# Transformer block: two grouped-query attention layers, each with top-2 LoRA-expert feed-forward

A Trainium2 kernel in Tile, and a series of changes to it. Each change is traced through the code, then its result is given.

For `x` of shape (8, 256, 512), so that `NT` is 2 and `NC` is 4, each batch element is a `block` generator that runs attention and feed-forward twice and yields between stages, 26 yields to a layer. A driver interleaves two blocks, the first nine steps ahead, so that one block's matmuls fill the other's gaps. Attention writes rotated query and key heads and the values into zero- or one-filled pads, puts each row's negated score maximum into a spare `q_pad` column, and transposes again so that the second score matmul subtracts it; the ones in `v_pad` give the softmax sum. ScalarE takes the exponentials and most copies out of PSUM, VectorE does the rotation products, maxima and most of the normalisation, and GpSimd adds the rotation products and fills pads and masks. Pools recycle slots per tag, and Tile orders every reader and writer from the order of the code.

## The inputs

The reference program's inputs, by name, type and shape:

~~~text
L0_attn_a_x: float32 [8, 256, 512]
L0_attn_a_w_qkv: float32 [512, 768]
L0_attn_a_w_o: float32 [512, 512]
L0_attn_b_wq: float32 [512, 512]
L0_attn_b_wk: float32 [512, 128]
L0_attn_b_wv: float32 [512, 128]
L0_attn_b_wo: float32 [512, 512]
L0_ffn_gate_w: float32 [8, 512]
L0_ffn_base_w: float32 [512, 512]
L0_ffn_base_b: float32 [512]
L0_ffn_lora_A: float32 [8, 16, 512]
L0_ffn_lora_B: float32 [8, 512, 16]
~~~

## The kernel

This version passes the check below.

~~~python
from contextlib import ExitStack
import concourse.bass as bass
import concourse.tile as tile
from concourse import mybir
from concourse.masks import make_identity
from concourse._compat import with_exitstack
F32 = mybir.dt.float32
U32 = mybir.dt.uint32
AF = mybir.ActivationFunctionType
ALU = mybir.AluOpType
AX = mybir.AxisListType
P = 128
HD = 16
NH = 32
NKV = 8
QK = (NH + NKV) * HD
NE = 8
R = 16
MASKED = -3.0e38
@with_exitstack
def hybrid_block_kernel(
    ctx: ExitStack,
    tc: tile.TileContext,
    x: bass.AP,
    wqkv_a: bass.AP,
    wo_a: bass.AP,
    wq_b: bass.AP,
    wk_b: bass.AP,
    wv_b: bass.AP,
    wo_b: bass.AP,
    gate_t: bass.AP,
    base_t: bass.AP,
    base_b: bass.AP,
    lora_a_t: bass.AP,
    lora_b: bass.AP,
    cos2: bass.AP,
    sin2: bass.AP,
    out: bass.AP,
):
    nc = tc.nc
    B, S, D = x.shape
    NT = S // P
    NC = D // P
    KV0 = NH * HD
    NQKV = KV0 + 2 * NKV * HD
    const = ctx.enter_context(tc.tile_pool(name="const", bufs=1))
    xp = ctx.enter_context(tc.tile_pool(name="xp", bufs=12))
    work = ctx.enter_context(tc.tile_pool(name="work", bufs=2))
    prob = ctx.enter_context(tc.tile_pool(name="prob", bufs=16))
    small = ctx.enter_context(tc.tile_pool(name="small", bufs=4))
    psw = ctx.enter_context(tc.tile_pool(name="psw", bufs=1, space=bass.MemoryType.PSUM))
    psn = ctx.enter_context(tc.tile_pool(name="psn", bufs=6, space=bass.MemoryType.PSUM))
    def load_x(b):
        tiles = []
        for t in range(NT):
            xt = xp.tile([P, D], F32, tag="x", name=f"x_{b}_{t}")
            nc.sync.dma_start(xt, x[b, t * P : (t + 1) * P, :])
            tiles.append(xt)
        return tiles
    x_in = {0: load_x(0)}
    def chunked(w):
        return w.rearrange("(c p) n -> p c n", p=P)
    wqkv_a_sb = const.tile([P, NC, NQKV], F32, name="wqkv_a_sb")
    nc.scalar.dma_start(wqkv_a_sb[:, 0:2, :], chunked(wqkv_a)[:, 0:2, :])
    nc.scalar.dma_start(wqkv_a_sb[:, 2:4, :], chunked(wqkv_a)[:, 2:4, :])
    cos_sb = const.tile([P, NT, HD], F32, name="cos_sb")
    nc.sync.dma_start(cos_sb, cos2.rearrange("(t p) d -> p t d", p=P))
    sin_sb = const.tile([P, NT, HD // 2, 2], F32, name="sin_sb")
    nc.sync.dma_start(
        sin_sb.rearrange("p t e o -> p t (e o)"), sin2.rearrange("(t p) d -> p t d", p=P)
    )
    wo_a_sb = const.tile([P, NC, D], F32, name="wo_a_sb")
    nc.sync.dma_start(wo_a_sb, chunked(wo_a))
    x_in[1] = load_x(1)
    gl_sb = const.tile([P, NC, NE + NE * R], F32, name="gl_sb")
    nc.sync.dma_start(gl_sb[:, :, 0:NE], chunked(gate_t))
    nc.sync.dma_start(gl_sb[:, :, NE:], chunked(lora_a_t))
    base_sb = const.tile([P, NC, D], F32, name="base_sb")
    nc.scalar.dma_start(base_sb, chunked(base_t))
    lora_b_sb = const.tile([P, D], F32, name="lora_b_sb")
    nc.sync.dma_start(lora_b_sb, lora_b)
    bias_sb = const.tile([P, D], F32, name="bias_sb")
    nc.sync.dma_start(bias_sb, base_b.partition_broadcast(P))
    wqkv_b_sb = const.tile([P, NC, NQKV], F32, name="wqkv_b_sb")
    nc.scalar.dma_start(wqkv_b_sb[:, :, 0:KV0], chunked(wq_b))
    nc.sync.dma_start(wqkv_b_sb[:, :, KV0:QK], chunked(wk_b))
    nc.sync.dma_start(wqkv_b_sb[:, :, QK:], chunked(wv_b))
    wo_b_sb = const.tile([P, NC, D], F32, name="wo_b_sb")
    nc.scalar.dma_start(wo_b_sb, chunked(wo_b))
    ident = const.tile([P, P], F32, name="ident")
    make_identity(nc, ident)
    neg_half = const.tile([P, 1], F32, name="neg_half")
    nc.gpsimd.memset(neg_half, -0.5)
    mask_sb = const.tile([P, P], F32, name="mask_sb")
    nc.gpsimd.memset(mask_sb, 0.0)
    nc.gpsimd.affine_select(
        out=mask_sb, in_=mask_sb, compare_op=ALU.is_ge, fill=MASKED, base=0,
        pattern=[[-1, P]], channel_multiplier=1,
    )
    expert = const.tile([P, NE], F32, name="expert")
    nc.gpsimd.iota(
        expert, pattern=[[1, NE]], base=0, channel_multiplier=0,
        allow_small_or_imprecise_dtypes=True,
    )
    q_pad, k_pad, v_pad = [], [], []
    for n in range(2 * NT):
        qp = const.tile([P, 2, 4, 4, 32], F32, name=f"q_pad{n}")
        nc.gpsimd.memset(qp, 0.0)
        q_pad.append(qp)
        kp = const.tile([P, 2, 4, 32], F32, name=f"k_pad{n}")
        nc.gpsimd.memset(kp, 0.0)
        nc.gpsimd.memset(kp[:, :, :, HD : HD + 1], 1.0)
        k_pad.append(kp)
        vp = const.tile([P, NKV, 32], F32, name=f"v_pad{n}")
        nc.gpsimd.memset(vp, 1.0)
        v_pad.append(vp)
    def transposed(src, n, tag, evict, bufs=2):
        dst = work.tile([P, n, P], F32, tag=tag, name=tag, bufs=bufs)
        for c0 in range(0, n, 4):
            m = min(4, n - c0)
            ps = psn.tile([P, 512], F32, tag="n", name="ps_t")
            for c in range(m):
                nc.tensor.transpose(
                    ps[:, c * P : (c + 1) * P], src[:, (c0 + c) * P : (c0 + c + 1) * P], ident
                )
            evict(
                dst[:, c0 : c0 + m, :].rearrange("p c t -> p (c t)"), ps[:, 0 : m * P]
            )
        return dst
    def layernorm_t(xt):
        stats = small.tile([P, 6], F32, tag="stats", name="stats")
        nc.vector.bn_stats(stats, xt)
        mv = small.tile([P, 2], F32, tag="mv", name="mv")
        nc.vector.bn_aggr(mv, stats)
        veps = small.tile([P, 1], F32, tag="veps", name="veps")
        nc.vector.tensor_scalar_add(veps, mv[:, 1:2], 1e-5)
        rstd = small.tile([P, 1], F32, tag="rstd", name="rstd")
        nc.gpsimd.tensor_tensor(rstd, veps, neg_half, ALU.pow)
        xn = work.tile([P, D], F32, tag="xn", name="xn")
        nc.vector.tensor_scalar(xn, xt, mv[:, 0:1], rstd, ALU.subtract, ALU.mult)
        return transposed(xn, NC, "xnT", nc.scalar.copy)
    def attention(slot, xs, wqkv_sb, wo_sb, res):
        qTs, kT = [], work.tile([P, 2, NT, P], F32, tag="kT", name="kT")
        for t in range(NT):
            qp, kp, vp = q_pad[slot * NT + t], k_pad[slot * NT + t], v_pad[slot * NT + t]
            xnT = layernorm_t(xs[t])
            yield
            ps = psw.tile([P, 1024], F32, tag="w", name="ps_qkv")
            for lo, hi in ((0, KV0), (KV0, NQKV)):
                for c in range(NC):
                    nc.tensor.matmul(
                        ps[:, lo:hi], xnT[:, c, :], wqkv_sb[:, c, lo:hi],
                        start=(c == 0), stop=(c == NC - 1),
                    )
            qk = ps[:, 0:QK].rearrange("p (h e o) -> p h e o", e=HD // 2, o=2)
            nhk = NH + NKV
            t1 = work.tile([P, nhk, HD], F32, tag="t1", name="t1")
            nc.vector.tensor_tensor(
                t1, ps[:, 0:QK].rearrange("p (h d) -> p h d", d=HD),
                cos_sb[:, t : t + 1, :].to_broadcast([P, nhk, HD]), ALU.mult,
            )
            t2 = work.tile([P, nhk, HD // 2, 2], F32, tag="t2", name="t2")
            for o in range(2):
                nc.vector.tensor_tensor(
                    t2[:, :, :, o], qk[:, :, :, 1 - o],
                    sin_sb[:, t : t + 1, :, o].to_broadcast([P, nhk, HD // 2]), ALU.mult,
                )
            nc.scalar.copy(
                vp[:, :, 0:HD], ps[:, QK:NQKV].rearrange("p (g d) -> p g d", d=HD)
            )
            t2f = t2.rearrange("p h e o -> p h (e o)")
            nc.gpsimd.tensor_tensor(
                qp[:, :, :, :, 0:HD].rearrange("p s j i d -> p i (s j) d"),
                t1[:, 0:NH, :].rearrange("p (i n) d -> p i n d", i=4),
                t2f[:, 0:NH, :].rearrange("p (i n) d -> p i n d", i=4), ALU.add,
            )
            nc.gpsimd.tensor_tensor(
                kp[:, :, :, 0:HD].rearrange("p s i d -> p i s d"),
                t1[:, NH:, :].rearrange("p (i s) d -> p i s d", i=4),
                t2f[:, NH:, :].rearrange("p (i s) d -> p i s d", i=4), ALU.add,
            )
            qf = qp.rearrange("p s j i d -> p (s j i d)")
            ps_k = psn.tile([P, 512], F32, tag="n", name="ps_k")
            for s in range(2):
                nc.tensor.transpose(
                    ps_k[:, s * P : (s + 1) * P], kp[:, s].rearrange("p i d -> p (i d)"), ident
                )
            nc.scalar.copy(kT[:, :, t, :], ps_k[:, 0 : 2 * P].rearrange("p (s k) -> p s k", s=2))
            qT1 = transposed(qf, 8, "qT1", nc.scalar.copy)
            yield
            nj = 4 // (t + 1)
            keys = (t + 1) * P
            for s in range(2):
                for j0 in range(0, 4, nj):
                    sc = [psn.tile([P, 512], F32, tag="n", name="ps_s1") for _ in range(4)]
                    scv = [z.rearrange("p (j k) -> p j k", j=nj) for z in sc]
                    for j in range(nj):
                        for i in range(4):
                            lo = 32 * i
                            nc.tensor.matmul(
                                scv[i][:, j, :],
                                qT1[lo : lo + HD, s * 4 + j0 + j, :],
                                kT[lo : lo + HD, s, 0 : t + 1, :].rearrange("p t k -> p (t k)"),
                                start=True, stop=True,
                            )
                    for i in range(4):
                        diag = scv[i][:, :, keys - P : keys]
                        nc.vector.tensor_tensor(
                            diag, diag, mask_sb.unsqueeze(1).to_broadcast([P, nj, P]), ALU.add
                        )
                        nc.vector.tensor_reduce(
                            qp[:, s, j0 : j0 + nj, i, HD], scv[i], AX.X, ALU.max, negate=True
                        )
                yield
            qTs.append(transposed(qf, 8, "qT2", nc.vector.tensor_copy, bufs=2 * NT))
            yield
        for t in range(NT):
            on = work.tile([P, D], F32, tag="on", name="on")
            for s in range(2):
                pr = {}
                for k in range(t + 1):
                    sc = [psn.tile([P, 512], F32, tag="n", name="ps_s2") for _ in range(4)]
                    for i in range(4):
                        lo = 32 * i
                        nc.tensor.matmul(
                            sc[i],
                            kT[lo : lo + HD + 1, s, k, :],
                            qTs[t][lo : lo + HD + 1, 4 * s : 4 * s + 4, :].rearrange("p j q -> p (j q)"),
                            start=True, stop=True,
                        )
                    for i in range(4):
                        pt = prob.tile([P, 4, P], F32, tag="pt", name="pt")
                        nc.scalar.activation(
                            pt, sc[i].rearrange("p (j q) -> p j q", j=4), AF.Exp, scale=0.25
                        )
                        if k == t:
                            nc.gpsimd.affine_select(
                                out=pt, in_=pt, compare_op=ALU.is_ge, fill=0.0, base=0,
                                pattern=[[0, 4], [1, P]], channel_multiplier=-1,
                            )
                        pr[k, i] = pt
                yield
                pv = psn.tile([P, 512], F32, tag="n", name="ps_pv")
                for k in range(t + 1):
                    for i in range(4):
                        nc.tensor.matmul(
                            pv[32 * i : 32 * i + 32, :],
                            v_pad[slot * NT + k][:, 2 * i + s, :],
                            pr[k, i].rearrange("p j q -> p (j q)"),
                            start=(k == 0), stop=(k == t),
                        )
                oT = work.tile([P, 512], F32, tag="oT", name="oT")
                nc.vector.tensor_copy(oT, pv)
                ps_o = psn.tile([P, 512], F32, tag="n", name="ps_o")
                for j in range(4):
                    nc.tensor.transpose(
                        ps_o[:, j * P : (j + 1) * P], oT[:, j * P : (j + 1) * P], ident
                    )
                ov = ps_o.rearrange("p (j i d) -> p j i d", j=4, i=4)
                rec = small.tile([P, 4, 4], F32, tag="rec", name="rec")
                nc.vector.reciprocal(rec, ov[:, :, :, HD])
                for i in range(4):
                    h0 = (8 * i + 4 * s) * HD
                    nc.vector.tensor_tensor(
                        on[:, h0 : h0 + 4 * HD].rearrange("p (j d) -> p j d", j=4),
                        ov[:, :, i, 0:HD],
                        rec[:, :, i : i + 1].to_broadcast([P, 4, HD]), ALU.mult,
                    )
                yield
            onT = transposed(on, NC, "onT", nc.scalar.copy)
            po = psn.tile([P, 512], F32, tag="n", name="ps_wo")
            for c in range(NC):
                nc.tensor.matmul(
                    po, onT[:, c, :], wo_sb[:, c, :], start=(c == 0), stop=(c == NC - 1)
                )
            xo = xp.tile([P, D], F32, tag="x", name="x_attn")
            nc.vector.tensor_tensor(xo, po, xs[t], ALU.add)
            res.append(xo)
            yield
    def ffn(xs, res):
        for t in range(NT):
            yT = layernorm_t(xs[t])
            yield
            pg = psn.tile([P, 512], F32, tag="n", name="ps_gl")
            for c in range(NC):
                nc.tensor.matmul(
                    pg[:, 0 : NE + NE * R], yT[:, c, :], gl_sb[:, c, :],
                    start=(c == 0), stop=(c == NC - 1),
                )
            pb = psn.tile([P, 512], F32, tag="n", name="ps_base")
            for c in range(NC):
                nc.tensor.matmul(pb, yT[:, c, :], base_sb[:, c, :], start=(c == 0), stop=False)
            xb = work.tile([P, D], F32, tag="xb", name="xb")
            nc.gpsimd.tensor_tensor(xb, xs[t], bias_sb, ALU.add)
            gl = work.tile([P, NE + NE * R], F32, tag="gl", name="gl")
            nc.scalar.copy(gl, pg[:, 0 : NE + NE * R])
            top = small.tile([P, 8], F32, tag="top", name="top")
            nc.vector.max(top, gl[:, 0:NE])
            idx = small.tile([P, 8], U32, tag="idx", name="idx")
            nc.vector.max_index(idx, top, gl[:, 0:NE])
            idf = small.tile([P, 2], F32, tag="idf", name="idf")
            nc.vector.tensor_copy(idf, idx[:, 0:2])
            w = small.tile([P, 4], F32, tag="w", name="w")
            nc.scalar.activation(w[:, 0:1], top[:, 0:1], AF.Exp, bias=top[:, 1:2], scale=-1.0)
            nc.vector.tensor_scalar(w[:, 1:2], w[:, 0:1], 1.0, 0.5, ALU.add, ALU.mult)
            nc.vector.reciprocal(w[:, 2:3], w[:, 1:2])
            nc.vector.tensor_tensor(w[:, 3:4], w[:, 0:1], w[:, 2:3], ALU.mult)
            wf = small.tile([P, 2, NE], F32, tag="wf", name="wf")
            for n in range(2):
                nc.vector.tensor_scalar(
                    wf[:, n, :], expert, idf[:, n : n + 1], w[:, 2 + n : 3 + n],
                    ALU.is_equal, ALU.mult,
                )
            we = small.tile([P, NE], F32, tag="we", name="we")
            nc.vector.tensor_tensor(we, wf[:, 0, :], wf[:, 1, :], ALU.add)
            lw = work.tile([P, NE, R], F32, tag="lw", name="lw")
            nc.vector.tensor_tensor(
                lw, gl[:, NE:].rearrange("p (e r) -> p e r", r=R),
                we.unsqueeze(2).to_broadcast([P, NE, R]), ALU.mult,
            )
            yield
            lwT = transposed(lw.rearrange("p e r -> p (e r)"), 1, "lwT", nc.scalar.copy)
            nc.tensor.matmul(pb, lwT[:, 0, :], lora_b_sb, start=False, stop=True)
            xo = xp.tile([P, D], F32, tag="x", name="x_ffn")
            nc.vector.tensor_tensor(xo, pb, xb, ALU.add)
            res.append(xo)
            yield
    def block(b):
        slot = b % 2
        xs = x_in.pop(b) if b in x_in else load_x(b)
        for n, (wqkv_sb, wo_sb) in enumerate(((wqkv_a_sb, wo_a_sb), (wqkv_b_sb, wo_b_sb))):
            res = []
            yield from attention(slot, xs, wqkv_sb, wo_sb, res)
            xs, res = res, []
            yield from ffn(xs, res)
            xs = res
        for t in range(NT):
            nc.sync.dma_start(out[b, t * P : (t + 1) * P, :], xs[t])
    waiting = [block(b) for b in range(B)]
    lead = next(z for z in [waiting.pop(0)])
    for _ in range(9):
        next(lead)
    live = [lead, waiting.pop(0)]
    while live:
        for z in list(live):
            try:
                next(z)
            except StopIteration:
                live.remove(z)
                if waiting:
                    live.append(waiting.pop(0))
def _rope_tables(seq):
    import numpy as np
    inv = 1.0 / np.power(np.float32(10000.0), np.arange(0, HD, 2, dtype=np.float32) / np.float32(HD))
    ang = np.arange(seq, dtype=np.float32)[:, None] * inv.astype(np.float32)[None, :]
    ang = ang.astype(np.float64)
    c, s = np.cos(ang), np.sin(ang)
    cos2 = np.stack([c, c], axis=-1).reshape(seq, HD).astype(np.float32)
    sin2 = np.stack([-s, s], axis=-1).reshape(seq, HD).astype(np.float32)
    return cos2, sin2
def kernel(**inputs):
    import numpy as np
    import concourse.bacc as bacc
    from concourse.bass_utils import run_bass_kernel_spmd
    a = {k: np.asarray(v) for k, v in inputs.items()}
    x = a["L0_attn_a_x"]
    D = x.shape[2]
    cos2, sin2 = _rope_tables(x.shape[1])
    ins = {
        "x": x,
        "wqkv_a": a["L0_attn_a_w_qkv"],
        "wo_a": a["L0_attn_a_w_o"],
        "wq_b": a["L0_attn_b_wq"],
        "wk_b": a["L0_attn_b_wk"],
        "wv_b": a["L0_attn_b_wv"],
        "wo_b": a["L0_attn_b_wo"],
        "gate_t": a["L0_ffn_gate_w"].T,
        "base_t": a["L0_ffn_base_w"].T,
        "base_b": a["L0_ffn_base_b"],
        "lora_a_t": a["L0_ffn_lora_A"].reshape(NE * R, D).T,
        "lora_b": a["L0_ffn_lora_B"].transpose(0, 2, 1).reshape(NE * R, D),
        "cos2": cos2,
        "sin2": sin2,
    }
    nc = bacc.Bacc("TRN2", target_bir_lowering=False, num_devices=1)
    arrays, args = {}, []
    for name, v in ins.items():
        v = np.ascontiguousarray(v)
        arrays[f"in_{name}"] = v
        args.append(
            nc.dram_tensor(f"in_{name}", v.shape, mybir.dt.from_np(v.dtype), kind="ExternalInput").ap()
        )
    args.append(nc.dram_tensor("out_0", x.shape, F32, kind="ExternalOutput").ap())
    with tile.TileContext(nc) as tc:
        hybrid_block_kernel(tc, *args)
    r = run_bass_kernel_spmd(nc, [arrays], core_ids=[0])
    return r.results[0]["out_0"]
~~~

## The check

Each version is built for the chip and then run in the instruction-level simulator with its race detector on. The run must end, and the outputs must be finite and agree with the reference within bounds. A version can fail by a data race (a PSUM bank conflict among them), a semaphore race, a deadlock, NaN or inf, wrong values, a read of memory that it has not written, or a refusal by the build. The simulator fills memory that was never written with NaN and refuses most reads of bytes that still belong to an earlier tile. Tile gives a tile its slot at its first write; tiles of one tag take their slots in the order in which the code first writes them, while other ready work may be reordered; a deadlock over slots is found when the kernel is built.

## Change 1, to the kernel above

~~~diff
--- before.py
+++ after.py
@@ -17,6 +17,8 @@
 NE = 8
 R = 16
 MASKED = -3.0e38
+LEAD = 9
+NSLOT = 3
 @with_exitstack
 def hybrid_block_kernel(
     ctx: ExitStack,
@@ -46,7 +48,7 @@
     const = ctx.enter_context(tc.tile_pool(name="const", bufs=1))
     xp = ctx.enter_context(tc.tile_pool(name="xp", bufs=12))
     work = ctx.enter_context(tc.tile_pool(name="work", bufs=2))
-    prob = ctx.enter_context(tc.tile_pool(name="prob", bufs=16))
+    prob = ctx.enter_context(tc.tile_pool(name="prob", bufs=12))
     small = ctx.enter_context(tc.tile_pool(name="small", bufs=4))
     psw = ctx.enter_context(tc.tile_pool(name="psw", bufs=1, space=bass.MemoryType.PSUM))
     psn = ctx.enter_context(tc.tile_pool(name="psn", bufs=6, space=bass.MemoryType.PSUM))
@@ -103,7 +105,7 @@
         allow_small_or_imprecise_dtypes=True,
     )
     q_pad, k_pad, v_pad = [], [], []
-    for n in range(2 * NT):
+    for n in range(NSLOT * NT):
         qp = const.tile([P, 2, 4, 4, 32], F32, name=f"q_pad{n}")
         nc.gpsimd.memset(qp, 0.0)
         q_pad.append(qp)
@@ -140,7 +142,7 @@
         nc.vector.tensor_scalar(xn, xt, mv[:, 0:1], rstd, ALU.subtract, ALU.mult)
         return transposed(xn, NC, "xnT", nc.scalar.copy)
     def attention(slot, xs, wqkv_sb, wo_sb, res):
-        qTs, kT = [], work.tile([P, 2, NT, P], F32, tag="kT", name="kT")
+        qTs, kT = [], work.tile([P, 2, NT, P], F32, tag="kT", name="kT", bufs=NSLOT)
         for t in range(NT):
             qp, kp, vp = q_pad[slot * NT + t], k_pad[slot * NT + t], v_pad[slot * NT + t]
             xnT = layernorm_t(xs[t])
@@ -212,7 +214,7 @@
                             qp[:, s, j0 : j0 + nj, i, HD], scv[i], AX.X, ALU.max, negate=True
                         )
                 yield
-            qTs.append(transposed(qf, 8, "qT2", nc.vector.tensor_copy, bufs=2 * NT))
+            qTs.append(transposed(qf, 8, "qT2", nc.vector.tensor_copy, bufs=NSLOT * NT))
             yield
         for t in range(NT):
             on = work.tile([P, D], F32, tag="on", name="on")
@@ -326,7 +328,7 @@
             res.append(xo)
             yield
     def block(b):
-        slot = b % 2
+        slot = b % NSLOT
         xs = x_in.pop(b) if b in x_in else load_x(b)
         for n, (wqkv_sb, wo_sb) in enumerate(((wqkv_a_sb, wo_a_sb), (wqkv_b_sb, wo_b_sb))):
             res = []
@@ -337,18 +339,17 @@
         for t in range(NT):
             nc.sync.dma_start(out[b, t * P : (t + 1) * P, :], xs[t])
     waiting = [block(b) for b in range(B)]
-    lead = next(z for z in [waiting.pop(0)])
-    for _ in range(9):
-        next(lead)
-    live = [lead, waiting.pop(0)]
-    while live:
+    live, step = [], 0
+    while live or waiting:
+        if waiting and len(live) < NSLOT and step >= 0:
+            live.append(waiting.pop(0))
+            step = -LEAD
+        step += 1
         for z in list(live):
             try:
                 next(z)
             except StopIteration:
                 live.remove(z)
-                if waiting:
-                    live.append(waiting.pop(0))
 def _rope_tables(seq):
     import numpy as np
     inv = 1.0 / np.power(np.float32(10000.0), np.arange(0, HD, 2, dtype=np.float32) / np.float32(HD))
~~~

The change keeps up to three `block` generators live, started at `LEAD` spacing, gives each its own pads, `kT` and `qT2` buffers through `NSLOT`, and cuts `prob` to 12 buffers. Two things are to be checked: whether the 12 `pt` slots suffice for all tiles held across a `yield`, and whether all the SBUF pools together still fit in a partition.

A (t, s) group writes 4·(t+1) `pt` tiles, yields, and reads them in the `pv` matmuls of the next step. A layer has 26 yields, and tiles are held at the 11th and 13th (4 each) and the 16th and 18th (8 each). Blocks enter in rounds 1, 10 and 19. In round 37 block 0 writes 4 for its second layer while block 2 stands at its 18th yield with 8 and block 1 holds none. That overlap of 12 is the largest, and 12 slots cover it.

Per partition, `const` holds 55.4375 KiB of weights, tables and masks plus six pad sets of 4 + 1 + 1 KiB, 91.4375 in all. `xp` takes 12 × 2 = 24. `work` takes 24 for `qT2`, 8 for `qT1`, 6 for `kT`, 10 for `t1` and `t2`, 24 for six 2 KiB pairs and 3.0625 for the rest, 75.0625.

These make 190.5 KiB. The Trainium skill's SBUF page leaves about 208 KiB usable, and `prob` with 12 × 2 = 24 KiB would reach 214.5. The build cannot place `prob`.

Verdict: the build refuses it.

Result: the version was refused by the build.

~~~text
ValueError: Not enough space for pool "prob" with 24 kb per partition, max_allocated=0 in MemoryType.SB. There was 17.34375 kb per partition left
  Pool allocated at kernel.py:51
  line 396, in kernel: hybrid_block_kernel(tc, *args)
~~~

## Change 2, to the kernel above

~~~diff
--- before.py
+++ after.py
@@ -17,6 +17,8 @@
 NE = 8
 R = 16
 MASKED = -3.0e38
+LEAD = 9
+NSLOT = 3
 @with_exitstack
 def hybrid_block_kernel(
     ctx: ExitStack,
@@ -103,17 +105,19 @@
         allow_small_or_imprecise_dtypes=True,
     )
     q_pad, k_pad, v_pad = [], [], []
-    for n in range(2 * NT):
-        qp = const.tile([P, 2, 4, 4, 32], F32, name=f"q_pad{n}")
-        nc.gpsimd.memset(qp, 0.0)
-        q_pad.append(qp)
-        kp = const.tile([P, 2, 4, 32], F32, name=f"k_pad{n}")
-        nc.gpsimd.memset(kp, 0.0)
-        nc.gpsimd.memset(kp[:, :, :, HD : HD + 1], 1.0)
-        k_pad.append(kp)
-        vp = const.tile([P, NKV, 32], F32, name=f"v_pad{n}")
-        nc.gpsimd.memset(vp, 1.0)
-        v_pad.append(vp)
+    def make_pads(engine):
+        for _ in range(NT):
+            n = len(q_pad)
+            qp = const.tile([P, 2, 4, 4, 32], F32, name=f"q_pad{n}")
+            engine.memset(qp, 0.0)
+            q_pad.append(qp)
+            kp = const.tile([P, 2, 4, 32], F32, name=f"k_pad{n}")
+            engine.memset(kp, 0.0)
+            engine.memset(kp[:, :, :, HD : HD + 1], 1.0)
+            k_pad.append(kp)
+            vp = const.tile([P, NKV, 32], F32, name=f"v_pad{n}")
+            engine.memset(vp, 1.0)
+            v_pad.append(vp)
     def transposed(src, n, tag, evict, bufs=2):
         dst = work.tile([P, n, P], F32, tag=tag, name=tag, bufs=bufs)
         for c0 in range(0, n, 4):
@@ -140,7 +144,7 @@
         nc.vector.tensor_scalar(xn, xt, mv[:, 0:1], rstd, ALU.subtract, ALU.mult)
         return transposed(xn, NC, "xnT", nc.scalar.copy)
     def attention(slot, xs, wqkv_sb, wo_sb, res):
-        qTs, kT = [], work.tile([P, 2, NT, P], F32, tag="kT", name="kT")
+        qTs, kT = [], work.tile([P, 2, NT, P], F32, tag="kT", name="kT", bufs=NSLOT)
         for t in range(NT):
             qp, kp, vp = q_pad[slot * NT + t], k_pad[slot * NT + t], v_pad[slot * NT + t]
             xnT = layernorm_t(xs[t])
@@ -154,12 +158,12 @@
                     )
             qk = ps[:, 0:QK].rearrange("p (h e o) -> p h e o", e=HD // 2, o=2)
             nhk = NH + NKV
-            t1 = work.tile([P, nhk, HD], F32, tag="t1", name="t1")
+            t1 = work.tile([P, nhk, HD], F32, tag="t1", name="t1", bufs=1)
             nc.vector.tensor_tensor(
                 t1, ps[:, 0:QK].rearrange("p (h d) -> p h d", d=HD),
                 cos_sb[:, t : t + 1, :].to_broadcast([P, nhk, HD]), ALU.mult,
             )
-            t2 = work.tile([P, nhk, HD // 2, 2], F32, tag="t2", name="t2")
+            t2 = work.tile([P, nhk, HD // 2, 2], F32, tag="t2", name="t2", bufs=1)
             for o in range(2):
                 nc.vector.tensor_tensor(
                     t2[:, :, :, o], qk[:, :, :, 1 - o],
@@ -212,7 +216,7 @@
                             qp[:, s, j0 : j0 + nj, i, HD], scv[i], AX.X, ALU.max, negate=True
                         )
                 yield
-            qTs.append(transposed(qf, 8, "qT2", nc.vector.tensor_copy, bufs=2 * NT))
+            qTs.append(transposed(qf, 8, "qT2", nc.vector.tensor_copy, bufs=NSLOT * NT))
             yield
         for t in range(NT):
             on = work.tile([P, D], F32, tag="on", name="on")
@@ -326,8 +330,12 @@
             res.append(xo)
             yield
     def block(b):
-        slot = b % 2
-        xs = x_in.pop(b) if b in x_in else load_x(b)
+        slot = b % NSLOT
+        if b < NSLOT:
+            make_pads(nc.vector if b == 0 else nc.gpsimd)
+        xs = x_in.pop(b)
+        if b + 1 < B and b + 1 not in x_in:
+            x_in[b + 1] = load_x(b + 1)
         for n, (wqkv_sb, wo_sb) in enumerate(((wqkv_a_sb, wo_a_sb), (wqkv_b_sb, wo_b_sb))):
             res = []
             yield from attention(slot, xs, wqkv_sb, wo_sb, res)
@@ -337,18 +345,17 @@
         for t in range(NT):
             nc.sync.dma_start(out[b, t * P : (t + 1) * P, :], xs[t])
     waiting = [block(b) for b in range(B)]
-    lead = next(z for z in [waiting.pop(0)])
-    for _ in range(9):
-        next(lead)
-    live = [lead, waiting.pop(0)]
-    while live:
+    live, step = [], 0
+    while live or waiting:
+        if waiting and len(live) < NSLOT and step >= 0:
+            live.append(waiting.pop(0))
+            step = -LEAD
+        step += 1
         for z in list(live):
             try:
                 next(z)
             except StopIteration:
                 live.remove(z)
-                if waiting:
-                    live.append(waiting.pop(0))
 def _rope_tables(seq):
     import numpy as np
     inv = 1.0 / np.power(np.float32(10000.0), np.arange(0, HD, 2, dtype=np.float32) / np.float32(HD))
~~~

The change runs up to three staggered blocks, creates each slot's pads inside `block` through `make_pads`, prefetches the next `x`, and single-buffers `t1` and `t2`. Two things are to be checked: whether the pads of each slot exist and are filled before `attention` indexes them, and whether the enlarged pads, `kT` and `qT2` fit in SBUF beside the 16 `prob` buffers.

`block` calls `make_pads` before `yield from attention`, under `if b < NSLOT`. The driver takes blocks from `waiting` in order, so block 0 appends entries 0 and 1, block 1 entries 2 and 3, block 2 entries 4 and 5. `slot * NT + t` with `slot = b % NSLOT` names those same entries, and later blocks reuse them. The memsets stand ahead of every access in code order, whichever engine issues them. The pads exist and are filled in time.

For space, `const` needs 55.4375 KiB per partition beside the pads. Three slots of two pad sets at 6 KiB add 36, giving 91.4375. `xp` adds 24. In `work`, `qT2` is 6 × 4 = 24, `kT` 3 × 2 = 6, `qT1` 8, single `t1` and `t2` 5, six 2 KiB pairs 24, and `gl`, `lw`, `lwT` 3.0625, together 70.0625.

That is 185.5 KiB before `prob`. The Trainium skill's SBUF page gives about 208 KiB usable. Sixteen `pt` buffers of 2 KiB need 32 and would end at 217.5, so `prob` is refused when the kernel is built.

Verdict: the build refuses it.

Result: the version was refused by the build.

~~~text
ValueError: Not enough space for pool "prob" with 32 kb per partition, max_allocated=0 in MemoryType.SB. There was 22.34375 kb per partition left
  Pool allocated at kernel.py:51
  line 402, in kernel: hybrid_block_kernel(tc, *args)
~~~

## Change 3, to the kernel above

~~~diff
--- before.py
+++ after.py
@@ -17,6 +17,8 @@
 NE = 8
 R = 16
 MASKED = -3.0e38
+LEAD = 9
+NSLOT = 3
 @with_exitstack
 def hybrid_block_kernel(
     ctx: ExitStack,
@@ -46,7 +48,7 @@
     const = ctx.enter_context(tc.tile_pool(name="const", bufs=1))
     xp = ctx.enter_context(tc.tile_pool(name="xp", bufs=12))
     work = ctx.enter_context(tc.tile_pool(name="work", bufs=2))
-    prob = ctx.enter_context(tc.tile_pool(name="prob", bufs=16))
+    prob = ctx.enter_context(tc.tile_pool(name="prob", bufs=9))
     small = ctx.enter_context(tc.tile_pool(name="small", bufs=4))
     psw = ctx.enter_context(tc.tile_pool(name="psw", bufs=1, space=bass.MemoryType.PSUM))
     psn = ctx.enter_context(tc.tile_pool(name="psn", bufs=6, space=bass.MemoryType.PSUM))
@@ -103,7 +105,7 @@
         allow_small_or_imprecise_dtypes=True,
     )
     q_pad, k_pad, v_pad = [], [], []
-    for n in range(2 * NT):
+    for n in range(NSLOT * NT):
         qp = const.tile([P, 2, 4, 4, 32], F32, name=f"q_pad{n}")
         nc.gpsimd.memset(qp, 0.0)
         q_pad.append(qp)
@@ -140,7 +142,7 @@
         nc.vector.tensor_scalar(xn, xt, mv[:, 0:1], rstd, ALU.subtract, ALU.mult)
         return transposed(xn, NC, "xnT", nc.scalar.copy)
     def attention(slot, xs, wqkv_sb, wo_sb, res):
-        qTs, kT = [], work.tile([P, 2, NT, P], F32, tag="kT", name="kT")
+        qTs, kT = [], work.tile([P, 2, NT, P], F32, tag="kT", name="kT", bufs=NSLOT)
         for t in range(NT):
             qp, kp, vp = q_pad[slot * NT + t], k_pad[slot * NT + t], v_pad[slot * NT + t]
             xnT = layernorm_t(xs[t])
@@ -154,12 +156,12 @@
                     )
             qk = ps[:, 0:QK].rearrange("p (h e o) -> p h e o", e=HD // 2, o=2)
             nhk = NH + NKV
-            t1 = work.tile([P, nhk, HD], F32, tag="t1", name="t1")
+            t1 = work.tile([P, nhk, HD], F32, tag="t1", name="t1", bufs=1)
             nc.vector.tensor_tensor(
                 t1, ps[:, 0:QK].rearrange("p (h d) -> p h d", d=HD),
                 cos_sb[:, t : t + 1, :].to_broadcast([P, nhk, HD]), ALU.mult,
             )
-            t2 = work.tile([P, nhk, HD // 2, 2], F32, tag="t2", name="t2")
+            t2 = work.tile([P, nhk, HD // 2, 2], F32, tag="t2", name="t2", bufs=1)
             for o in range(2):
                 nc.vector.tensor_tensor(
                     t2[:, :, :, o], qk[:, :, :, 1 - o],
@@ -212,7 +214,7 @@
                             qp[:, s, j0 : j0 + nj, i, HD], scv[i], AX.X, ALU.max, negate=True
                         )
                 yield
-            qTs.append(transposed(qf, 8, "qT2", nc.vector.tensor_copy, bufs=2 * NT))
+            qTs.append(transposed(qf, 8, "qT2", nc.vector.tensor_copy, bufs=NSLOT * NT))
             yield
         for t in range(NT):
             on = work.tile([P, D], F32, tag="on", name="on")
@@ -326,8 +328,10 @@
             res.append(xo)
             yield
     def block(b):
-        slot = b % 2
-        xs = x_in.pop(b) if b in x_in else load_x(b)
+        slot = b % NSLOT
+        xs = x_in.pop(b)
+        if b + 1 < B and b + 1 not in x_in:
+            x_in[b + 1] = load_x(b + 1)
         for n, (wqkv_sb, wo_sb) in enumerate(((wqkv_a_sb, wo_a_sb), (wqkv_b_sb, wo_b_sb))):
             res = []
             yield from attention(slot, xs, wqkv_sb, wo_sb, res)
~~~

The change provides three slots of pads, `kT` and `qT2` under the old two-block driver, prefetches the next `x`, single-buffers `t1` and `t2`, and cuts `prob` to 9. Two things are to be checked: whether nine `pt` slots cover the tiles the two interleaved blocks hold at once, and whether each `x_in.pop(b)` finds tiles already loaded within the 12 `xp` buffers.

A group holds 4 or 8 `pt` tiles across one `yield`: 4 at yields 11 and 13 of a layer, 8 at 16 and 18, and again 26 yields on. The lead makes nine steps first, so paired blocks stand 9 or 10 yields apart, and no two holding yields differ by 9 or 10. In the round where the lead ends, its partner makes step 44 and then has no group left to write. It ends nine rounds later, before the newcomer's 11th step, and the next block again starts nine behind. The peak is one group of 8, and nine slots hold it.

`x_in` starts with entries 0 and 1. Block 1 loads entry 2 as it starts, and every later block that has a successor loads that entry, so each `x_in.pop(b)` finds its key. A block needs at most three `xp` tiles, two inputs or results and the `xo` being written; two blocks and one prefetched pair make 8 of 12.

The pools total 91.4375 + 24 + 70.0625 + 18 + 1.625 = 205.125 KiB per partition, below 208.

Verdict: it passes the check.

Result: the version passed the check.

## Change 4, on top of change 3

~~~diff
--- before.py
+++ after.py
@@ -328,10 +328,8 @@
             res.append(xo)
             yield
     def block(b):
-        slot = b % NSLOT
-        xs = x_in.pop(b)
-        if b + 1 < B and b + 1 not in x_in:
-            x_in[b + 1] = load_x(b + 1)
+        slot = b % 2
+        xs = x_in.pop(b) if b in x_in else load_x(b)
         for n, (wqkv_sb, wo_sb) in enumerate(((wqkv_a_sb, wo_a_sb), (wqkv_b_sb, wo_b_sb))):
             res = []
             yield from attention(slot, xs, wqkv_sb, wo_sb, res)
@@ -341,18 +339,17 @@
         for t in range(NT):
             nc.sync.dma_start(out[b, t * P : (t + 1) * P, :], xs[t])
     waiting = [block(b) for b in range(B)]
-    lead = next(z for z in [waiting.pop(0)])
-    for _ in range(9):
-        next(lead)
-    live = [lead, waiting.pop(0)]
-    while live:
+    live, step = [], 0
+    while live or waiting:
+        if waiting and len(live) < NSLOT and step >= 0:
+            live.append(waiting.pop(0))
+            step = -LEAD
+        step += 1
         for z in list(live):
             try:
                 next(z)
             except StopIteration:
                 live.remove(z)
-                if waiting:
-                    live.append(waiting.pop(0))
 def _rope_tables(seq):
     import numpy as np
     inv = 1.0 / np.power(np.float32(10000.0), np.arange(0, HD, 2, dtype=np.float32) / np.float32(HD))
~~~

The change switches the driver to up to three staggered live blocks, assigns pads by `b % 2`, and loads `x` when a block starts instead of prefetching it. Two things are to be checked: whether the nine `prob` buffers cover every `pt` held across a `yield`, and whether each block's `v_pad` contents stay intact until its last `pv` matmul.

Blocks 0, 1 and 2 enter in rounds 1, 10 and 19. `pt` tiles are held at yields 11, 13, 16 and 18 of each 26-yield layer. Among these three, two blocks meet only in round 37, where block 0 writes 4 while block 2 still holds 8. That exceeds nine slots, but block 2's `pv` matmuls need none of the new tiles. Three `ps_s2` tiles remain held, and the other three `psn` slots serve block 1's copies and then `ps_pv`, so those ready matmuls go ahead and free `pt` slots. This place drains.

With `slot = b % 2`, blocks 0 and 2 both use `v_pad[0]` and `v_pad[1]`. Block 2 copies its values there in its steps 2 and 7, rounds 20 and 25. Block 0 copies its second-layer values there in its steps 28 and 33, rounds 28 and 33. Block 2 reads them for `pv` in steps 12, 14, 17 and 19, rounds 30, 32, 35 and 37.

Block 2 therefore weights block 0's values. The accesses are ordered, so nothing races. Block 5 takes block 3's values in the same way, and both batch elements come out wrong.

Verdict: it gives wrong values.

Result: the version gave wrong values.

~~~text
output 0 (8, 256, 512): relative error 6.439e-02 (under 2e-2 is asked for); farthest at (5, 0, 501): 2.580991744995117 for -0.3131026327610016
~~~

## Change 5, on top of change 3

~~~diff
--- before.py
+++ after.py
@@ -48,7 +48,7 @@
     const = ctx.enter_context(tc.tile_pool(name="const", bufs=1))
     xp = ctx.enter_context(tc.tile_pool(name="xp", bufs=12))
     work = ctx.enter_context(tc.tile_pool(name="work", bufs=2))
-    prob = ctx.enter_context(tc.tile_pool(name="prob", bufs=9))
+    prob = ctx.enter_context(tc.tile_pool(name="prob", bufs=16))
     small = ctx.enter_context(tc.tile_pool(name="small", bufs=4))
     psw = ctx.enter_context(tc.tile_pool(name="psw", bufs=1, space=bass.MemoryType.PSUM))
     psn = ctx.enter_context(tc.tile_pool(name="psn", bufs=6, space=bass.MemoryType.PSUM))
@@ -341,18 +341,17 @@
         for t in range(NT):
             nc.sync.dma_start(out[b, t * P : (t + 1) * P, :], xs[t])
     waiting = [block(b) for b in range(B)]
-    lead = next(z for z in [waiting.pop(0)])
-    for _ in range(9):
-        next(lead)
-    live = [lead, waiting.pop(0)]
-    while live:
+    live, step = [], 0
+    while live or waiting:
+        if waiting and len(live) < NSLOT and step >= 0:
+            live.append(waiting.pop(0))
+            step = -LEAD
+        step += 1
         for z in list(live):
             try:
                 next(z)
             except StopIteration:
                 live.remove(z)
-                if waiting:
-                    live.append(waiting.pop(0))
 def _rope_tables(seq):
     import numpy as np
     inv = 1.0 / np.power(np.float32(10000.0), np.arange(0, HD, 2, dtype=np.float32) / np.float32(HD))
~~~

The change replaces the two-block driver with one that keeps up to three blocks live at `LEAD` spacing, and raises `prob` from 9 to 16 buffers. Two things are to be checked: whether `const`, `xp`, `work`, `small` and the larger `prob` fit together in an SBUF partition, and whether 12 `xp` buffers cover three live blocks plus the prefetched `x`.

`const` carries 55.4375 KiB per partition of weights, tables and masks, and `range(NSLOT * NT)` adds six pad sets of 4 + 1 + 1 KiB, 91.4375 in all. `xp` is 12 × 2 = 24. `work` has `qT2` at 6 × 4 = 24, `qT1` 8, `kT` 6, single `t1` and `t2` 5, six 2 KiB pairs 24, and `gl`, `lw`, `lwT` 3.0625, together 70.0625. The three pools reach 185.5 KiB. Of 224 KiB active, 16 go to DMA descriptors, which leaves about 208. `prob` at 16 × 2 = 32 KiB would end at 217.5, before `small` is counted.

A block holds at most two `xp` tiles between steps, and a third only while `xo` is written beside the tile it is added to. Three live blocks need at most 9. Each starting block pops its own entry and loads at most one successor, so at most one pair waits in `x_in`. The total is at most 11 of 12, and that place holds.

The space does not: the build runs out of partition when it places `prob`.

Verdict: the build refuses it.

Result: the version was refused by the build.

~~~text
ValueError: Not enough space for pool "prob" with 32 kb per partition, max_allocated=0 in MemoryType.SB. There was 22.34375 kb per partition left
  Pool allocated at kernel.py:51
  line 398, in kernel: hybrid_block_kernel(tc, *args)
~~~

## Change 6, on top of change 3

~~~diff
--- before.py
+++ after.py
@@ -94,28 +94,32 @@
     neg_half = const.tile([P, 1], F32, name="neg_half")
     nc.gpsimd.memset(neg_half, -0.5)
     mask_sb = const.tile([P, P], F32, name="mask_sb")
-    nc.gpsimd.memset(mask_sb, 0.0)
-    nc.gpsimd.affine_select(
-        out=mask_sb, in_=mask_sb, compare_op=ALU.is_ge, fill=MASKED, base=0,
-        pattern=[[-1, P]], channel_multiplier=1,
-    )
+    maskT_sb = const.tile([P, P], F32, name="maskT_sb")
+    for m, sign in ((mask_sb, 1), (maskT_sb, -1)):
+        nc.gpsimd.memset(m, 0.0)
+        nc.gpsimd.affine_select(
+            out=m, in_=m, compare_op=ALU.is_ge, fill=MASKED, base=0,
+            pattern=[[-sign, P]], channel_multiplier=sign,
+        )
     expert = const.tile([P, NE], F32, name="expert")
     nc.gpsimd.iota(
         expert, pattern=[[1, NE]], base=0, channel_multiplier=0,
         allow_small_or_imprecise_dtypes=True,
     )
     q_pad, k_pad, v_pad = [], [], []
-    for n in range(NSLOT * NT):
-        qp = const.tile([P, 2, 4, 4, 32], F32, name=f"q_pad{n}")
-        nc.gpsimd.memset(qp, 0.0)
-        q_pad.append(qp)
-        kp = const.tile([P, 2, 4, 32], F32, name=f"k_pad{n}")
-        nc.gpsimd.memset(kp, 0.0)
-        nc.gpsimd.memset(kp[:, :, :, HD : HD + 1], 1.0)
-        k_pad.append(kp)
-        vp = const.tile([P, NKV, 32], F32, name=f"v_pad{n}")
-        nc.gpsimd.memset(vp, 1.0)
-        v_pad.append(vp)
+    def make_pads(engine):
+        for _ in range(NT):
+            n = len(q_pad)
+            qp = const.tile([P, 2, 4, 4, 32], F32, name=f"q_pad{n}")
+            engine.memset(qp, 0.0)
+            q_pad.append(qp)
+            kp = const.tile([P, 2, 4, 32], F32, name=f"k_pad{n}")
+            engine.memset(kp, 0.0)
+            engine.memset(kp[:, :, :, HD : HD + 1], 1.0)
+            k_pad.append(kp)
+            vp = const.tile([P, NKV, 32], F32, name=f"v_pad{n}")
+            engine.memset(vp, 1.0)
+            v_pad.append(vp)
     def transposed(src, n, tag, evict, bufs=2):
         dst = work.tile([P, n, P], F32, tag=tag, name=tag, bufs=bufs)
         for c0 in range(0, n, 4):
@@ -156,7 +160,7 @@
                     )
             qk = ps[:, 0:QK].rearrange("p (h e o) -> p h e o", e=HD // 2, o=2)
             nhk = NH + NKV
-            t1 = work.tile([P, nhk, HD], F32, tag="t1", name="t1", bufs=1)
+            t1 = work.tile([P, nhk, HD], F32, tag="t1", name="t1")
             nc.vector.tensor_tensor(
                 t1, ps[:, 0:QK].rearrange("p (h d) -> p h d", d=HD),
                 cos_sb[:, t : t + 1, :].to_broadcast([P, nhk, HD]), ALU.mult,
@@ -231,15 +235,13 @@
                             start=True, stop=True,
                         )
                     for i in range(4):
+                        scv = sc[i].rearrange("p (j q) -> p j q", j=4)
+                        if k == t:
+                            nc.vector.tensor_tensor(
+                                scv, scv, maskT_sb.unsqueeze(1).to_broadcast([P, 4, P]), ALU.add
+                            )
                         pt = prob.tile([P, 4, P], F32, tag="pt", name="pt")
-                        nc.scalar.activation(
-                            pt, sc[i].rearrange("p (j q) -> p j q", j=4), AF.Exp, scale=0.25
-                        )
-                        if k == t:
-                            nc.gpsimd.affine_select(
-                                out=pt, in_=pt, compare_op=ALU.is_ge, fill=0.0, base=0,
-                                pattern=[[0, 4], [1, P]], channel_multiplier=-1,
-                            )
+                        nc.scalar.activation(pt, scv, AF.Exp, scale=0.25)
                         pr[k, i] = pt
                 yield
                 pv = psn.tile([P, 512], F32, tag="n", name="ps_pv")
@@ -329,6 +331,8 @@
             yield
     def block(b):
         slot = b % NSLOT
+        if b < NSLOT:
+            make_pads(nc.vector if b == 0 else nc.gpsimd)
         xs = x_in.pop(b)
         if b + 1 < B and b + 1 not in x_in:
             x_in[b + 1] = load_x(b + 1)
@@ -341,18 +345,17 @@
         for t in range(NT):
             nc.sync.dma_start(out[b, t * P : (t + 1) * P, :], xs[t])
     waiting = [block(b) for b in range(B)]
-    lead = next(z for z in [waiting.pop(0)])
-    for _ in range(9):
-        next(lead)
-    live = [lead, waiting.pop(0)]
-    while live:
+    live, step = [], 0
+    while live or waiting:
+        if waiting and len(live) < NSLOT and step >= 0:
+            live.append(waiting.pop(0))
+            step = -LEAD
+        step += 1
         for z in list(live):
             try:
                 next(z)
             except StopIteration:
                 live.remove(z)
-                if waiting:
-                    live.append(waiting.pop(0))
 def _rope_tables(seq):
     import numpy as np
     inv = 1.0 / np.power(np.float32(10000.0), np.arange(0, HD, 2, dtype=np.float32) / np.float32(HD))
~~~

The change runs three staggered blocks, builds pads in `make_pads`, double-buffers `t1`, and masks diagonal scores by adding `maskT_sb` in PSUM before `AF.Exp`. Two things are to be checked: whether `maskT_sb` masks exactly the keys later than each query in the key-by-query layout, and whether the SBUF pools, with `maskT_sb` and the second `t1` buffer added, fit in a partition.

The second score matmul puts keys on partitions, from `kT`, and queries along the free axis. For `maskT_sb` the sign is -1, so `affine_select` keeps 0.0 where query − key ≥ 0 and writes `MASKED` elsewhere. It is added only when `k == t`, broadcast over the four `j`, and 0.25 times -3.0e38 gives an exponential of 0. Exactly the later keys are removed.

Per partition, `const` is 55.4375 KiB, plus 0.5 for `maskT_sb` and 36 for six pad sets: 91.9375. `xp` is 24. `work` is 24 for `qT2`, 8 `qT1`, 6 `kT`, 5 for two `t1`, 2.5 `t2`, 24 for six 2 KiB pairs and 3.0625 for the rest: 72.5625. `prob` is 9 × 2 = 18. These four reach 206.5.

In `small`, each tile is padded to a multiple of 32 bytes. Nine tags take 32, `rec` and `wf` take 64, so 416 bytes times four buffers is 1.625 KiB. The sum is 208.125 KiB, while the Trainium skill's SBUF page leaves about 208, so `prob` still fits and `small`, the last SBUF pool, is refused.

Verdict: the build refuses it.

Result: the version was refused by the build.

~~~text
ValueError: Not enough space for pool "small" with 1.625 kb per partition, max_allocated=0 in MemoryType.SB. There was 1.34375 kb per partition left
  Pool allocated at kernel.py:52
  line 402, in kernel: hybrid_block_kernel(tc, *args)
~~~
